# A change to a kernel

A Trainium2 kernel in raw Bass. Each change is traced through the code before it is run; then its result is given, and at the end why.

## The kernel

This version passes the check below. Parts that the changes do not touch are left out, as marked.

~~~python
import concourse.bass as bass
from concourse import mybir
from contextlib import ExitStack, contextmanager
def gps_layer_program(nc, x, row, col, weight, gnn_wT, gnn_b, qkv_wT, ln1_g, ln1_b, mix_w1T, mix_b1,
                      mix_w2T, mix_b2, ln2_g, ln2_b, router_w, router_b, exp_w1, exp_b1, exp_w2, exp_b2,
                      ffn_g, ffn_b, out, xg_dram):
    f32, bf16, i32, u32 = mybir.dt.float32, mybir.dt.bfloat16, mybir.dt.int32, mybir.dt.uint32
    f32r = mybir.dt.float32r
    ALU, ACT, AX = mybir.AluOpType, mybir.ActivationFunctionType, mybir.AxisListType
    P = 128
    N, C = out.shape
    TILES = x.shape[0] // P
    PAIRS = TILES // 2
    LAST = N - (TILES - 1) * P
    H, HD = 8, C // 8
    HH = H // 2
    CC = C // P
    EPS_ATTN, EPS_LN = 1e-6, 1e-5
    NE, FF = exp_w1.shape[0], exp_w1.shape[2]
    FJ = FF // P
    TOPK = 2
    CAPACITY = float(-(-N * 5 // (4 * NE)))
    EK = row.shape[1]
    GC = 13
    NG = EK // GC
    LC = 64
    assert NG * GC == EK and NG % 4 == 0 and TILES + GC + (TILES * (P - 1)) // P <= LC
    GS = 4
    SETS = NG // GS
    CH = GS * GC
    QS4, CQ = SETS // 2, 2 * CH
    assert CQ <= P and CH <= P // 2 and QS4 * TILES <= 512 and 2 * SETS * TILES + 2 * TILES <= 512
    HAND = 6
    HANDS = 3
    RC = HANDS * HAND
    ROUNDS = 2 * PAIRS
    SA = 3
    GA = SA * GS
    COLS_A = -(-(GA * GC * P - TILES * (P - 1)) // P)
    COLS = EK + TILES - 1
    STEPS_A, STEPS_B = 2 * TILES, TILES
    WIDE_A, WIDE_B = GA * STEPS_A, (NG - GA) * STEPS_B
    BIDS = -(-COLS // RC)
    HANDS_A = COLS_A // HAND
    PER = HAND // 2
    PAIRS_A = HANDS_A * PER
    LATER = NG - GA
    assert GA % 4 == 0 and COLS_A % HAND == 0 and COLS % 2 == 0 and COLS <= 512
    assert WIDE_A // 2 <= 512 and WIDE_B <= 512
    VE = P + HH
    NH = TOPK * FJ
    BLK = 2 * P
    UPS = 4
    NBLK = N // BLK
    EARLY = PAIRS // 2
    RIDE, RIDERS = 6, 9
    assert (RIDERS - 1) * RIDE < LAST <= RIDERS * RIDE and RIDERS + 1 < N // BLK
    assert NBLK == PAIRS and NBLK % 2 == 0 and NH == 8
    ctx = ExitStack()
    with ctx:
        def sb(name, shape, dt=f32):
            return scope.enter_context(nc.sbuf_tensor(name, shape, dt))
        def sem(name):
            return ctx.enter_context(nc.semaphore(name))
        scope = ctx
        X = sb("X", [P, TILES * C])
        XN = sb("XN", [P, TILES * C])
        XS = sb("XS", [P, 2, C])
        ST = sb("ST", [P, TILES * 6])
        MV = sb("MV", [P, TILES, 2])
        SD = sb("SD", [P, TILES])
        RS = sb("RS", [P, TILES])
        NM = sb("NM", [P, TILES])
        ROWC = sb("ROWC", [P, 5, C])
        B2R, L2G, L2B, FG, FB = (ROWC[:, n, :] for n in range(5))
        carrier = sb("carrier", [P, 1])
        eps_ln = sb("eps_ln", [P, 1])
        warm = sb("warm", [P, 1])
        ident = sb("ident", [P, P])
        iota = sb("iota", [P, P])
        iota_c = sb("iota_c", [P, COLS])
        ones = sb("ones", [P, P])
        onesb = sb("onesb", [P, P], bf16)
        before_me = sb("before_me", [P, P], bf16)
        zerosb = sb("zerosb", [P, P], bf16)
        zeros = sb("zeros", [P, P])
        RW = sb("RW", [P, CC, NE])
        RB = sb("RB", [1, NE])
        mhalf = sb("mhalf", [P, 1])
        scope = ctx.enter_context(ExitStack())
        until_ffn = scope
        XT = sb("XT", [P, CC, 2, P])
        XGS = sb("XGS", [P, 2, 2, C])
        QKVW = sb("QKVW", [P, CC, 3 * C])
        GW = sb("GW", [P, CC, C])
        L1G = sb("L1G", [P, CC])
        L1B = sb("L1B", [P, CC])
        GNB = sb("GNB", [P, C])
        B1C = sb("B1C", [P, CC])
        iota_i = sb("iota_i", [P, COLS], i32)
        local_p = sb("local_p", [P, 1])
        local_i = sb("local_i", [P, 1], i32)
        hmask = sb("hmask", [P, VE])
        BID = sb("BID", [1, BIDS, -(-RC // 4) * 4], i32)
        VX = sb("VX", [P, 2, CC, VE])
        ARENA = sb("ARENA", [P, 8464])
        def arena(at, *shape):
            n = 1
            for d in shape:
                n *= d
            flat = ARENA[:, at:at + n]
            if len(shape) == 1:
                return flat
            names = "abc"[:len(shape)]
            inner = {k: d for k, d in zip(names[1:], shape[1:])}
            return flat.rearrange(f"p ({' '.join(names)}) -> p {' '.join(names)}", **inner)
        WIDE = WIDE_A + WIDE_B
        EBIGF, EE = arena(0, EK), arena(EK, 2, WIDE)
        LB, DCB = arena(EK + 2 * WIDE, WIDE), arena(EK + 3 * WIDE, WIDE)
        CMP, F01 = arena(EK + 4 * WIDE, 2, COLS), arena(EK + 4 * WIDE + 2 * COLS, 2, SETS, TILES)
        OIB, ASB, LHB = arena(0, 2, GC, P), arena(3328, 2, GC, P), arena(6656, 2, GC, LC)
        RING, SEL = arena(0, RC, C), arena(4608, 2 * HAND, P)
        SW, SLO = arena(6144, COLS), arena(6144 + COLS, COLS)
        SPI, SLI, SIX = (arena(6144 + k * COLS, COLS).bitcast(i32) for k in (2, 3, 4))
        assert EK + 4 * WIDE + 2 * COLS + 2 * SETS * TILES <= 8464 and 6144 + 5 * COLS <= 8464 and RC * C <= 4608
        scope = ctx.enter_context(ExitStack())
        EROW = sb("EROW", [P, EK], i32)
        ECOL = sb("ECOL", [P, EK], i32)
        EW = sb("EW", [P, EK])
        EBI = sb("EBI", [P, EK], i32)
        EBF = sb("EBF", [P, EK], bf16)
        LANE = sb("LANE", [P, EK])
        LCOL = sb("LCOL", [P, EK])
        EPC = sb("EPC", [P, EK])
        ECOLF, EROWF = LCOL, LANE
        SLOT = sb("SLOT", [P, EK])
        SLOTI = EBI
        TMPI = sb("TMPI", [P, EK], i32)
        JMAP = sb("JMAP", [P, NG])
        JPAIR = sb("JPAIR", [P, NG // 2])
        OH = sb("OH", [P, TILES, EK], bf16)
        MT = sb("MT", [P, SETS, TILES, GC], bf16)
        SELJ = sb("SELJ", [P, GS, P], bf16)
        PRD = sb("PRD", [P, 2, TILES, GC])
        LHA = sb("LHA", [P, 2, GC, LC])
        OIA = sb("OIA", [P, 2, GC, P])
        GSW = sb("GSW", [P, GA // 2 + 2, P])
        GSP = sb("GSP", [P, GA // 2 + 2, P])
        OJ = sb("OJ", [P, 2, COLS])
        sort_scope = scope
        scope = ctx.enter_context(ExitStack())
        CNT = sb("CNT", [P, QS4, TILES], bf16)
        TRI = sb("TRI", [P, 6, P], bf16)
        PLACE = sb("PLACE", [P, GS, GC])
        MKF = sb("MKF", [P, GC])
        MK = sb("MK", [P, GC], bf16)
        J1 = sb("J1", [P, GS])
        RS8 = sb("RS8", [P, SETS, TILES])
        F01I = sb("F01I", [P, 2, SETS, TILES], i32)
        TCH = sb("TCH", [P, SETS, TILES])
        LINC = sb("LINC", [P, SETS, TILES])
        LOFF = sb("LOFF", [P, SETS, TILES])
        LREL = sb("LREL", [P, SETS, TILES])
        S0 = sb("S0", [P, SETS, TILES])
        S0I = sb("S0I", [P, SETS, TILES], i32)
        TP = sb("TP", [P, SETS, TILES], bf16)
        DC = sb("DC", [P, SETS, TILES])
        DCA = sb("DCA", [P, SA, TILES])
        DD = sb("DD", [P, SETS - SA, TILES])
        L2 = sb("L2", [P, SA, 2, TILES])
        D2 = sb("D2", [P, SA, 2, TILES])
        CBF = sb("CBF", [P, 1, TILES])
        BW = sb("BW", [P, 1])
        NBI = sb("NBI", [P, 2, TILES], i32)
        NBF = sb("NBF", [P, 2, TILES])
        CBI = sb("CBI", [P, 2, TILES])
        CB = sb("CB", [P, 2, TILES])
        CBD = sb("CBD", [P, 2, TILES])
        CBP = sb("CBP", [P, 2])
        scope.close()
        scope = sort_scope
        ASA = sb("ASA", [P, 2, GC, P])
        scope.close()
        scope = until_ffn
        W1 = sb("W1", [P, CC, C])
        W2 = sb("W2", [P, CC, C])
        QT = sb("QT", [P, CC, TILES * P])
        NK = sb("NK", [P, 2, C])
        EXK = sb("EXK", [P, 2, C])
        KS = sb("KS", [P, 2, C])
        NQ = sb("NQ", [P, CC, 2 * P])
        QR = sb("QR", [P, CC, 2 * P])
        KR = sb("KR", [P, 2, C])
        EQ = sb("EQ", [P, CC, 2 * P])
        KVM = sb("KVM", [P, CC, VE])
        DEN = sb("DEN", [P, 2, H])
        RZ = sb("RZ", [P, 2, H])
        TX = sb("TX", [P, 2, C])
        TN = sb("TN", [P, 2, C])
        NM2 = sb("NM2", [P, 2])
        ST2 = sb("ST2", [P, 2, 2, 6])
        MV2 = sb("MV2", [P, 2, 2, 2])
        SD2 = sb("SD2", [P, 2, 2])
        RS2 = sb("RS2", [P, 2, 2])
        HS = sb("HS", [P, CC, 2, P])
        apart = sb("apart", [P, 400])
        FB1A = sb("FB1A", [P, NE, FJ])
        FW1A = sb("FW1A", [P, NE, CC, FF])
        scope.close()
        scope = ctx
        QH = sb("QH", [P, CC, (TILES - 1) * P + RIDERS * RIDE], f32r)
        QL = sb("QL", [P, CC, (TILES - 1) * P + RIDERS * RIDE], f32r)
        MEANR = sb("MEANR", [P, C])
        NMS = sb("NMS", [P, 1])
        MEAN = sb("MEAN", [P, CC])
        R = sb("R", [1, 12, NE])
        RI = sb("RI", [1, NE], u32)
        WB = sb("WB", [P, TOPK])
        W1H = sb("W1H", [P, TOPK, CC, FF], f32r)
        W1L = sb("W1L", [P, TOPK, CC, FF], f32r)
        FB1 = sb("FB1", [P, TOPK, FJ])
        FB2 = sb("FB2", [P, TOPK, C])
        B2C = sb("B2C", [P, C])
        HF = sb("HF", [P, UPS, BLK + RIDE])
        Y = sb("Y", [P, 2, C])
        YN = sb("YN", [P, 2, C])
        YO = sb("YO", [P, 2, C])
        ST3 = sb("ST3", [P, 2, 6])
        MV3 = sb("MV3", [P, 2, 2])
        VE3 = sb("VE3", [P, 2])
        RS3 = sb("RS3", [P, 2])
        scope = ctx.enter_context(ExitStack())
        FW2 = sb("FW2", [P, NH, C])
        HFH0 = sb("HFH0", [P, NH, BLK + RIDE], f32r)
        HFL0 = sb("HFL0", [P, NH, BLK + RIDE], f32r)
        W2H = sb("W2H", [P, NH, C], f32r)
        W2L = sb("W2L", [P, NH, C], f32r)
        HFH = [HFH0, sb("HFH1", [P, NH, BLK + RIDE], f32r)]
        HFL = [HFL0, sb("HFL1", [P, NH, BLK + RIDE], f32r)]
        ENDH = sb("ENDH", [P, NH, RIDERS * RIDE], f32r)
        ENDL = sb("ENDL", [P, NH, RIDERS * RIDE], f32r)
        bank = [ctx.enter_context(nc.psum_tensor(f"bank{n}", [P, 512], f32)) for n in range(8)]
        x_in = [sem(f"x_in{n}") for n in range(2)]
        w_in = sem("w_in")
        w12_in = sem("w12_in")
        epc_ready = sem("epc_ready")
        parts_ready = sem("parts_ready")
        gw_in = sem("gw_in")
        e_in = sem("e_in")
        iota_ready = sem("iota_ready")
        ones_ready = sem("ones_ready")
        pool_const = sem("pool_const")
        dve_const = sem("dve_const")
        stats_done = sem("stats_done")
        aggr_done = sem("aggr_done")
        std_ready = sem("std_ready")
        rstd_ready = sem("rstd_ready")
        xn_ready = sem("xn_ready")
        tp_done = [sem(f"tp_done{s}") for s in range(2)]
        xt_ready = [sem(f"xt_ready{s}") for s in range(2)]
        g_done = [sem(f"g_done{s}") for s in range(2)]
        xg_evac = [sem(f"xg_evac{s}") for s in range(2)]
        xg_out = [sem(f"xg_out{s}") for s in range(2)]
        dve_step = sem("dve_step")
        act_step = sem("act_step")
        pool_step = sem("pool_step")
        oh_made = sem("oh_made")
        counted = sem("counted")
        cnt_ready = sem("cnt_ready")
        prefix_done = sem("prefix_done")
        tp_ready = sem("tp_ready")
        m_ready = sem("m_ready")
        dd_ready = sem("dd_ready")
        ee_ready = sem("ee_ready")
        el_done = sem("el_done")
        lb_ready = sem("lb_ready")
        ed_done = sem("ed_done")
        ed_read = sem("ed_read")
        rank_done = [sem(f"rank_done{s}") for s in range(2)]
        rank_read = [sem(f"rank_read{s}") for s in range(2)]
        bid_cmp = sem("bid_cmp")
        bid_sum = sem("bid_sum")
        bid_ready = sem("bid_ready")
        lh_ready = sem("lh_ready")
        as_ready = sem("as_ready")
        ap_ready = sem("ap_ready")
        oi_ready = [sem(f"oi_ready{s}") for s in range(4)]
        grp_done = sem("grp_done")
        gs_ready = [sem(f"gs_ready{j}") for j in range(2)]
        oj_ready = [sem(f"oj_ready{j}") for j in range(2)]
        placed = [sem(f"placed{j}") for j in range(2)]
        lanes_ready = sem("lanes_ready")
        table_done = sem("table_done")
        slots_ready = sem("slots_ready")
        x_biased = sem("x_biased")
        gathered = [sem(f"gathered{h}") for h in range(HANDS)]
        sel_ready = sem("sel_ready")
        chunk_mm = [sem(f"chunk_mm{s}") for s in range(2)]
        x_added = sem("x_added")
        a_tp = sem("a_tp")
        a_xt = sem("a_xt")
        kv_done = [sem(f"kv_done{s}") for s in range(2)]
        nk_ready = sem("nk_ready")
        ek_ready = sem("ek_ready")
        ks_ready = sem("ks_ready")
        kvacc_done = sem("kvacc_done")
        q_done = sem("q_done")
        nq_ready = sem("nq_ready")
        eq_ready = sem("eq_ready")
        qt_ready = sem("qt_ready")
        kv_summed = sem("kv_summed")
        kvm_ready = sem("kvm_ready")
        t_done = sem("t_done")
        var1 = sem("var1")
        sd1 = sem("sd1")
        nm1 = sem("nm1")
        x1_ready = sem("x1_ready")
        x1tp = sem("x1tp")
        x1t = sem("x1t")
        h_done = sem("h_done")
        hs_ready = sem("hs_ready")
        y_done = sem("y_done")
        y_used = sem("y_used")
        var2 = sem("var2")
        sd2 = sem("sd2")
        b_done = sem("b_done")
        f_stats = sem("f_stats")
        f_var = sem("f_var")
        f_sd = sem("f_sd")
        f_rstd = sem("f_rstd")
        f_xn = sem("f_xn")
        f_tp = sem("f_tp")
        f_qh = sem("f_qh")
        f_ql = sem("f_ql")
        nm_summed = sem("nm_summed")
        mean_done = sem("mean_done")
        mean_ready = sem("mean_ready")
        mean_turned = sem("mean_turned")
        mean_col = sem("mean_col")
        logits_done = sem("logits_done")
        r_shift = sem("r_shift")
        r_exp = sem("r_exp")
        topi_ready = sem("topi_ready")
        topw_ready = sem("topw_ready")
        wb_done = sem("wb_done")
        up_in = sem("up_in")
        down_in = sem("down_in")
        b2_in = sem("b2_in")
        fb1_ready = sem("fb1_ready")
        w2_scaled = sem("w2_scaled")
        up_done = sem("up_done")
        gelu_done = sem("gelu_done")
        end_high = sem("end_high")
        end_low = sem("end_low")
        hl_ready = sem("hl_ready")
        down_done = [sem(f"down_done{s}") for s in range(2)]
        y_read = [sem(f"y_read{s}") for s in range(2)]
        w1_split = sem("w1_split")
        b2_ready = sem("b2_ready")
        res_ready = sem("res_ready")
        v3_ready = sem("v3_ready")
        rs3_ready = sem("rs3_ready")
        yo_ready = [sem(f"yo_ready{s}") for s in range(2)]
        out_done = [sem(f"out_done{s}") for s in range(2)]
        WEIGHTS_IN = 16 * 12
        block = ctx.enter_context(nc.Block())
        def tile(t):
            return bass.ds(t * C, C)
        def toks(t, n=P):
            return bass.ds(t * P, n)
        X_PARTS = ((0, TILES // 2), (TILES // 2, TILES))
        BATCHES = ((0, 12), (12, TILES))
        AHEAD = 8
        EL_AFTER, LB_AFTER, ED_AFTER, BID_AFTER = (16, 16, 18), (17, 17, 19), (19, 20, 23), 24
        RANKS_FROM = 12
        EARLY_RANKS = (GA + 4) // 2
        ROOT_AFTER = 7
        W_PS = (NG - 4) * GC
        assert P + W_PS <= 512
        STEP_PAIRS = (PAIRS_A - PER) // LATER
        assert RC // 2 > PAIRS_A - STEP_PAIRS * LATER >= PER
        B_PAIRS = 7
        B_FIRST = COLS // 2 - 12 - B_PAIRS * PAIRS
        def a_at(i):
            return PAIRS_A + (B_FIRST - PAIRS_A) * i // PAIRS
        assert all(a_at(i + 1) - a_at(i) >= 4 for i in range(PAIRS))
        def b_at(i):
            return B_FIRST + B_PAIRS * i
        TURNS = list(range(AHEAD)) + [TILES - 1] + list(range(AHEAD, TILES - 1))
        def place_of(t):
            return TURNS.index(t)
        def turned_tile(t):
            n = place_of(t)
            return bank[n if n < 4 else 6 + n % 2][:, 0:C]
        def rides(b):
            return 1 <= b <= RIDERS
        def width_of(b):
            return BLK + RIDE if rides(b) else BLK
        def block_at(b):
            return b * BLK + RIDE * min(max(b - 1, 0), RIDERS)
        def turned_into(q, t):
            if t < TILES - 1:
                return q[:, :, bass.ds(block_at(t // 2) + t % 2 * P, P)]
            return q[:, :, block_at(1):block_at(RIDERS + 1)].rearrange("p c (b w) -> p c b w", w=BLK + RIDE)[:, :, :, BLK:BLK + RIDE]
        def turned_from(t):
            turned = turned_tile(t).rearrange("p (c n) -> p c n", n=P)
            if t < TILES - 1:
                return turned
            return turned[:, :, 0:RIDERS * RIDE].rearrange("p c (b w) -> p c b w", w=RIDE)
        def batch_of(t):
            return next(n for n, (lo, hi) in enumerate(BATCHES) if lo <= t < hi)
        def with_block(b):
            return [t for t in (AHEAD + 2 * b, AHEAD + 2 * b + 1) if t < TILES - 1]
        iota_ps, ew_ps = bank[4][:, 0:P], bank[4][:, P:P + W_PS]
        def before(G):
            return G - 4 if G < GA else G - 2
        def turn(G):
            return G % 4 if G < GA else G % 2
        def buffer_of(a, b, G):
            return (a if turn(G) < 2 else b)[:, turn(G) % 2, :, :]
        def weighed(G):
            return G // 2 + 1 if G < GA else GA // 2 + G - GA + 1
        def moved(G):
            return 2 * (G // 4) + G % 2 + 1
        def upto(n):
            return STEP_PAIRS * n
        PIECES = ((0, WIDE_A // 2), (WIDE_A // 2, WIDE_A), (WIDE_A, WIDE))
        def piece_bank(n, k):
            return bank[6 + (3 * n + k) % 2]
        def held(G):
            return G // 2 if G < GA else GA // 2 + G // 2 % 2
        def pair_bank(pair):
            return bank[(2 if pair < PAIRS_A else 6) + pair % 2]
        def per_chunk(m, G, n):
            return m[:, G * GC:(G + 1) * GC].rearrange("p (k o) -> p k o", o=1).to_broadcast([P, GC, n])
        def per_row(n):
            return iota_ps[:, 0:n].rearrange("p (o m) -> p o m", o=1).to_broadcast([P, GC, n])
        class Chain:
            def __init__(self, eng, s):
                self.eng, self.s, self.n, self.local = eng, s, 0, 0
            def mark(self, ins):
                ins.then_inc(self.s, 1)
                self.n = self.n + 1
                self.local += 1
            def settle(self):
                self.eng.wait_ge(self.s, self.n)
            def link(self, ins):
                self.mark(ins)
                self.settle()
            @contextmanager
            def loop(self, trips, per, first=0):
                base = self.n
                with self.eng.Fori(first, first + trips) as i:
                    self.n, self.local = i * per + (base - first * per), 0
                    yield i
                    assert self.local == per, (self.local, per)
                self.n = base + trips * per
        @block.sync
        def _(sp):
            sp.dma_start(EROW[:, :], row).then_inc(e_in, 16)
            sp.dma_start(ECOL[:, :], col).then_inc(e_in, 16)
            sp.dma_start(EW[:, :], weight).then_inc(e_in, 16)
            for n, (lo, hi) in enumerate(X_PARTS):
                sp.dma_start(X[:, lo * C:hi * C].rearrange("p (t c) -> p t c", c=C),
                             x[lo * P:hi * P, :].rearrange("(t p) c -> p t c", p=P)).then_inc(x_in[n], 16)
            sp.dma_start(GW[:, :, :], gnn_wT.rearrange("(c p) o -> p c o", p=P)).then_inc(gw_in, 16)
            sp.dma_start(QKVW[:, :, :], qkv_wT.rearrange("(c p) o -> p c o", p=P)).then_inc(w_in, 16)
            sp.dma_start(L1G[:, :], ln1_g).then_inc(w_in, 16)
            sp.dma_start(L1B[:, :], ln1_b).then_inc(w_in, 16)
            for dst, src in ((B2R, mix_b2), (L2G, ln2_g), (L2B, ln2_b),
                             (FG, ffn_g), (FB, ffn_b), (GNB[:, :], gnn_b)):
                sp.dma_start(dst, src.to_broadcast([P, C])).then_inc(w_in, 16)
            sp.dma_start(B1C[:, :], mix_b1).then_inc(w_in, 16)
            sp.dma_start(RW[:, :, :], router_w.rearrange("(c p) o -> p c o", p=P)).then_inc(w_in, 16)
            sp.dma_start(RB[:, :], router_b).then_inc(w_in, 16)
            def store_xg(h, q, n=2):
                for s in range(n):
                    sp.wait_ge(xg_evac[s], 2 * h + (q + 1))
                sp.dma_start(xg_dram[bass.ds((4 * h + 2 * q) * P, n * P), :].rearrange("(t p) c -> p t c", p=P),
                             XGS[:, q, 0:n, :]).then_inc(xg_out[q], 16)
            with sp.Fori(0, PAIRS // 2) as h:
                store_xg(h, 0)
                store_xg(h, 1)
            store_xg(PAIRS // 2, 0, n=1)
            sp.wait_ge(slots_ready, 2)
            sp.dma_start(W1[:, :, :], mix_w1T.rearrange("(c p) o -> p c o", p=P)).then_inc(w12_in, 16)
            sp.dma_start(W2[:, :, :], mix_w2T.rearrange("(c p) o -> p c o", p=P)).then_inc(w12_in, 16)
            sp.dma_start(FB1A[:, :, :], exp_b1.rearrange("e p j -> p e j")).then_inc(up_in, 16)
            for e in range(NE):
                sp.wait_ge(chunk_mm[0], PAIRS_A // 2 + 1 + (e + 1) * (RC // 2))
                sp.dma_start(FW1A[:, e, :, :], exp_w1[e, :, :].rearrange("(c p) f -> p c f", p=P)).then_inc(up_in, 16)
            sp.wait_ge(topi_ready, 1)
            chosen = [sp.value_load(RI[0:1, e:e + 1], min_val=0, max_val=NE - 1) for e in range(TOPK)]
            for e, v in enumerate(chosen):
                sp.dma_start(FW2[:, e * FJ:(e + 1) * FJ, :], exp_w2[bass.ds(v, 1), :, :].rearrange("e (j p) d -> p (e j) d", p=P)).then_inc(down_in, 16)
            for e, v in enumerate(chosen):
                sp.dma_start(FB2[:, e, :], exp_b2[bass.ds(v, 1), :].to_broadcast([P, C])).then_inc(b2_in, 16)
            def store_out(b, s, rows=P):
                sp.wait_ge(yo_ready[s], b + 1)
                sp.dma_start(out[bass.ds((2 * b + s) * P, rows), :], YO[0:rows, s, :]).then_inc(out_done[s], 16)
            with sp.Fori(0, NBLK) as b:
                store_out(b, 0)
                store_out(b, 1)
            store_out(NBLK, 0, LAST)
            for s in range(2):
                sp.wait_ge(out_done[s], 16 * (NBLK + (s == 0)))
        @block.gpsimd
        def _(pool):
            chain = Chain(pool, pool_step)
            chain.mark(pool.iota(iota_i[:, :], pattern=[[1, COLS]], base=0, channel_multiplier=0))
            chain.mark(pool.iota(local_i[:, :], pattern=[[0, 1]], base=0, channel_multiplier=1))
            chain.settle()
            pool.tensor_copy(iota[:, :], iota_i[:, 0:P]).then_inc(iota_ready, 1)
            pool.memset(onesb[:, :], 1.0)
            pool.memset(zerosb[:, :], 0.0).then_inc(ones_ready, 1)
            for m in (ident, ones, zeros, before_me, hmask):
                chain.mark(pool.memset(m[:, :], 0.0 if m.name in ("ident", "zeros") else 1.0))
            chain.mark(pool.memset(TRI[:, :, :], 1.0))
            chain.mark(pool.memset(RS8[:, :, :], 1.0))
            chain.mark(pool.memset(eps_ln[:, :], EPS_LN))
            chain.mark(pool.memset(mhalf[:, :], -0.5))
            chain.mark(pool.memset(VX[:, :, :, :], 1.0))
            chain.settle()
            chain.mark(pool.affine_select(out=ident[:, :], in_=ident[:, :], compare_op=ALU.not_equal, fill=1.0,
                                          base=0, pattern=[[-1, P]], channel_multiplier=1))
            chain.mark(pool.affine_select(out=before_me[:, :], in_=before_me[:, :], compare_op=ALU.is_ge, fill=0.0,
                                          base=-1, pattern=[[1, P]], channel_multiplier=-1))
            for base, cm, hs in ((0, 1, -HD), (HD - 1, -1, HD)):
                chain.link(pool.affine_select(out=hmask[:, 0:P].rearrange("p (h d) -> p h d", d=HD),
                                              in_=hmask[:, 0:P].rearrange("p (h d) -> p h d", d=HD),
                                              compare_op=ALU.is_ge, fill=0.0, base=base,
                                              pattern=[[hs, HH], [0, HD]], channel_multiplier=cm))
                chain.link(pool.affine_select(out=hmask[:, P:VE], in_=hmask[:, P:VE],
                                              compare_op=ALU.is_ge, fill=0.0, base=base,
                                              pattern=[[hs, HH]], channel_multiplier=cm))
            chain.mark(pool.memset(RS8[:, :, 0:1], 0.0))
            for h in range(2):
                halves = TRI[:, h, :].rearrange("p (u c) -> p u c", u=2)
                chain.mark(pool.affine_select(out=halves, in_=halves, compare_op=ALU.is_ge, fill=0.0,
                                              base=h * CH - 1, pattern=[[0, 2], [1, P // 2]], channel_multiplier=-1))
                for kind in range(2):
                    for u in range(2):
                        groups = TRI[:, 2 * (kind + 1) + h, u * P // 2:u * P // 2 + CH].rearrange("p (j k) -> p j k", k=GC)
                        chain.mark(pool.affine_select(out=groups, in_=groups, compare_op=ALU.is_ge, fill=0.0,
                                                      base=h * CH + kind * GC - 1, pattern=[[GC, GS], [0, GC]],
                                                      channel_multiplier=-1))
            chain.settle()
            pool.tensor_copy(iota_c[:, :], iota_i[:, :]).then_inc(pool_const, 1)
            def rank_table(n):
                pool.tensor_tensor(MT[:, n, :, :], TP[:, n, :].rearrange("p (b o) -> p b o", o=1).to_broadcast([P, TILES, GC]),
                                   MK[:, :].rearrange("p (o k) -> p o k", o=1).to_broadcast([P, TILES, GC]), ALU.mult).then_inc(m_ready, 1)
            pool.wait_ge(tp_ready, 1)
            for n in range(SETS):
                rank_table(n)
            pool.wait_ge(parts_ready, 1)
            chain.link(pool.tensor_tensor(EPC[:, :], ECOLF[:, :], EROWF[:, :], ALU.add))
            pool.tensor_tensor(EPC[:, :], EPC[:, :], EBIGF[:, :], ALU.add).then_inc(epc_ready, 1)
            pool.wait_ge(dd_ready, 1)
            def spread_rows(n, m, sets, width, lo, hi):
                shape = [P // 2, sets, GS, width]
                first_chunk = PLACE[0:P // 2, :, 0:1].rearrange("p (o j) k -> p o j k", o=1).to_broadcast(shape)
                pool.tensor_tensor(EE[0:P // 2, n, lo:hi].rearrange("p (s j b) -> p s j b", s=sets, j=GS),
                                   m.rearrange("p s (o b) -> p s o b", o=1).to_broadcast(shape),
                                   first_chunk, ALU.mult).then_inc(ee_ready, 1)
            for n, (first, later) in enumerate(((L2, LOFF[0:P // 2, SA:SETS, :]), (D2, DD[0:P // 2, :, :]))):
                spread_rows(n, first[0:P // 2, :, :, :].rearrange("p s h b -> p s (h b)"), SA, STEPS_A, 0, WIDE_A)
                spread_rows(n, later, SETS - SA, STEPS_B, WIDE_A, WIDE)
            pool.wait_ge(w_in, WEIGHTS_IN)
            chain.link(pool.tensor_tensor(L2B, L2B, GNB[:, :], ALU.add))
            for t in range(TILES):
                pool.wait_ge(xn_ready, t + 1)
                pool.tensor_tensor(X[:, tile(t)], X[:, tile(t)], L2B, ALU.add).then_inc(x_biased, 1)
            def group_columns(G):
                pool.wait_ge(lh_ready, G + 1)
                if before(G) >= 0:
                    pool.wait_ge(grp_done, before(G) + 1)
                lh, into = buffer_of(LHA, LHB, G), buffer_of(ASA, ASB, G)
                made = pool.tensor_tensor(into[:, :, LC:2 * LC], lh, per_chunk(EPC, G, LC), ALU.mult)
                if G < GA and G % 2:
                    made = pool.tensor_tensor(into[:, :, 0:LC], lh, per_chunk(EW, G, LC), ALU.mult)
                made.then_inc(ap_ready, 1)
            def gather(c):
                r, at = divmod(c, RC)
                k = at % HAND
                if r and k % 2 == 0:
                    pair = (c - RC) // 2
                    pool.wait_ge(chunk_mm[pair % 2], pair // 2 + 1)
                pool.indirect_dma_start(RING[:, at, :], None, xg_dram,
                                        bass.IndirectOffsetOnAxis(ap=SIX[:, c:c + 1], axis=0)
                                        ).then_inc(gathered[at // HAND], 16)
            pool.wait_ge(epc_ready, 1)
            for G in range(GA + 1):
                group_columns(G)
            pool.wait_ge(slots_ready, 1)
            pool.wait_ge(xg_out[0], 16 * (PAIRS // 2 + 1))
            pool.wait_ge(xg_out[1], 16 * (PAIRS // 2))
            issued = 0
            for n in range(LATER):
                so_far = min(COLS_A, 2 * upto(n + 1) + 8)
                for c in range(issued, so_far):
                    gather(c)
                issued = so_far
                if n + 1 < LATER:
                    group_columns(GA + n + 1)
            for c in range(issued, COLS_A):
                gather(c)
            pool.wait_ge(slots_ready, 2)
            for c in range(COLS_A, COLS):
                gather(c)
            def residuals(t):
                pool.wait_ge(f_tp, place_of(t) + 1)
                pool.tensor_tensor(XN[:, tile(t)], XN[:, tile(t)], B2C[:, :], ALU.add).then_inc(res_ready, 1)
                pool.tensor_tensor(X[:, tile(t)], X[:, tile(t)], FB, ALU.add).then_inc(res_ready, 1)
            def rstd3(n, s):
                pool.wait_ge(v3_ready, n + 1)
                pool.tensor_tensor(RS3[:, s:s + 1], VE3[:, s:s + 1], mhalf[:, :], ALU.pow).then_inc(rs3_ready, 1)
            def collect(b):
                at = slice((b - 1) * RIDE, b * RIDE)
                pool.wait_ge(hl_ready, b * NH + NH)
                pool.tensor_copy(ENDH[:, :, at], HFH[b % 2][:, :, BLK:BLK + RIDE]).then_inc(end_high, 1)
                pool.tensor_copy(ENDL[:, :, at], HFL[b % 2][:, :, BLK:BLK + RIDE]).then_inc(end_low, 1)
            pool.wait_ge(b2_ready, 1)
            pool.wait_ge(mean_done, 1)
            residuals(0)
            residuals(1)
            collect(1)
            for t in range(2, TILES):
                residuals(t)
                rstd3(t - 2, t % 2)
                if t % 2 and rides(t // 2 + 1):
                    collect(t // 2 + 1)
            rstd3(TILES - 2, 1)
            rstd3(TILES - 1, 0)
        @block.scalar
        def _(act):
            act.wait_ge(pool_const, 1)
            act.activation(warm[0:1, 0:1], eps_ln[0:1, 0:1], ACT.Sqrt)
            act.wait_ge(e_in, 48)
            act.activation(ECOLF[:, :], ECOL[:, :], ACT.Copy, scale=float(P))
            act.copy(EROWF[:, :], EROW[:, :])
            act.wait_ge(oh_made, 1)
            act.activation(EBIGF[:, :], EBF[:, :], ACT.Copy, scale=-float(P)).then_inc(parts_ready, 1)
            act.wait_ge(counted, 1)
            act.copy(CNT[0:CQ, :, :], bank[6][0:CQ, 0:QS4 * TILES].rearrange("p (s b) -> p s b", b=TILES)).then_inc(cnt_ready, 1)
            def x_deviations(n):
                lo, hi = X_PARTS[n]
                act.wait_ge(aggr_done, n + 1)
                act.activation(SD[:, lo:hi], MV[:, lo:hi, 1], ACT.Sqrt, bias=eps_ln[:, 0:1]).then_inc(std_ready, 1)
            def normalise(t):
                act.wait_ge(rstd_ready, 1 if t < X_PARTS[1][0] else 2)
                act.activation(XN[:, tile(t)], X[:, tile(t)], ACT.Identity, bias=NM[:, t:t + 1],
                               scale=RS[:, t:t + 1]).then_inc(xn_ready, 1)
            def xg_evacuate(t):
                h, rest = divmod(t, 4)
                q, s = divmod(rest, 2)
                act.wait_ge(g_done[s], t // 2 + 1)
                act.wait_ge(xg_out[q], h * 16)
                act.copy(XGS[:, q, s, :], bank[1 + s][:, 0:C]).then_inc(xg_evac[s], 1)
            def xg_tile(t):
                s = t % 2
                act.wait_ge(tp_done[s], t // 2 + 1)
                act.wait_ge(g_done[s], t // 2)
                act.copy(XT[:, :, s, :], bank[3 * s][:, 0:C].rearrange("p (c n) -> p c n", n=P)).then_inc(xt_ready[s], 1)
                if t >= 2:
                    xg_evacuate(t - 2)
                if t + 2 < TILES:
                    normalise(t + 2)
            x_deviations(0)
            normalise(0)
            normalise(1)
            for t in range(TILES):
                xg_tile(t)
                if t == ROOT_AFTER:
                    x_deviations(1)
                for k, (lo, hi) in enumerate(PIECES):
                    if t == LB_AFTER[k]:
                        act.wait_ge(el_done, k + 1)
                        act.copy(LB[:, lo:hi], piece_bank(0, k)[:, 0:hi - lo]).then_inc(lb_ready, 1)
            xg_evacuate(TILES - 2)
            xg_evacuate(TILES - 1)
            chain = Chain(act, act_step)
            act.wait_ge(lanes_ready, 1)
            def lanes(G):
                if before(G) >= 0:
                    act.wait_ge(grp_done, before(G) + 1)
                into = buffer_of(OIA, OIB, G)
                for k in range(GC):
                    ins = act.activation(into[:, k, :], iota[:, :], ACT.Abs, scale=-1.0, bias=LANE[:, G * GC + k:G * GC + k + 1])
                chain.link(ins)
                act.activation(into, into, ACT.Relu, scale=-1.0, bias=ones[:, 0:1]).then_inc(oi_ready[G % 4], 1)
            def evacuate(G):
                u = G % 2
                act.wait_ge(grp_done, G + 1)
                if G >= GA + 4:
                    act.wait_ge(placed[1], GA // 4 + (G - GA) // 2 - 1)
                act.copy(GSW[u * LC:(u + 1) * LC, held(G), :], bank[turn(G)][0:LC, 0:P])
                act.copy(GSP[u * LC:(u + 1) * LC, held(G), :], bank[turn(G)][LC:2 * LC, 0:P]).then_inc(gs_ready[G // 2 % 2], 1)
            lanes(4)
            for G in range(0, GA, 2):
                evacuate(G)
                evacuate(G + 1)
                if G + 6 < GA:
                    lanes(G + 6)
            for n in range(LATER):
                G = GA + n
                if G % 4 == 0:
                    act.wait_ge(lanes_ready, n // 4 + 1)
                if n >= 2:
                    evacuate(G - 2)
                lanes(G)
            evacuate(NG - 2)
            evacuate(NG - 1)
            for s in range(2):
                act.wait_ge(g_done[s], PAIRS + (s == 0))
            def loop_a(i, slots):
                m = len(slots)
                act.wait_ge(a_tp, i + 1)
                if i:
                    act.wait_ge(q_done, i)
                act.copy(XT[:, :, 0:m, :], bank[0][:, 0:m * C].rearrange("p (s c n) -> p c s n", c=CC, n=P)).then_inc(a_xt, 1)
                if i:
                    act.wait_ge(ks_ready, i)
                    act.wait_ge(kvacc_done, i)
                for s in slots:
# ... lines 725 to 744 left out
            def b_std(i, slots, m, var, sd):
                act.wait_ge(var, i + 1)
                act.activation(SD2[:, m, 0:len(slots)], MV2[:, m, 0:len(slots), 1], ACT.Sqrt, bias=eps_ln[:, 0:1]).then_inc(sd, 1)
# ... lines 748 to 792 left out
            def ffn_deviation(n):
                lo, hi = BATCHES[n]
                act.wait_ge(f_var, n + 1)
                act.activation(SD[:, lo:hi], MV[:, lo:hi, 1], ACT.Sqrt, bias=eps_ln[:, 0:1]).then_inc(f_sd, 1)
            def ffn_normalise(ts):
                for t in ts:
                    act.wait_ge(f_rstd, batch_of(t) + 1)
                    act.activation(XN[:, tile(t)], X[:, tile(t)], ACT.Identity, bias=NM[:, t:t + 1],
                                   scale=RS[:, t:t + 1]).then_inc(f_xn, 1)
            def ffn_high(ts):
                for t in ts:
                    act.wait_ge(f_tp, place_of(t) + 1)
                    act.copy(turned_into(QH, t), turned_from(t)).then_inc(f_qh, 1)
            def router_exp(n, width):
                act.wait_ge(r_shift, n + 1)
                act.activation(R[0:1, 11, 0:width], R[0:1, 10, 0:width], ACT.Exp).then_inc(r_exp, 1)
# ... lines 809 to 844 left out
        def _(dve):
            chain = Chain(dve, dve_step)
            V = nc.vector
            def bcast(ap, shape):
                return ap.to_broadcast(shape)
            def settle_for_aggr():
                chain.settle()
                V.memset(carrier[0:1, 0:1], 0.0)
# ... lines 853 to 863 left out
            def tile_statistics(t, done):
                V.bn_stats(ST[:, bass.ds(t * 6, 6)], X[:, tile(t)]).then_inc(done, 1)
# ... lines 866 to 878 left out
            def x_statistics(n):
                lo, hi = X_PARTS[n]
                dve.wait_ge(x_in[n], 16)
                for t in range(lo, hi):
                    tile_statistics(t, stats_done)
                dve.wait_ge(stats_done, hi)
                mean_and_variance(lo, hi).then_inc(aggr_done, 1)
                chain.settle()
            def x_scales(n):
                lo, hi = X_PARTS[n]
                dve.wait_ge(aggr_done, n + 1)
                dve.wait_ge(std_ready, n + 1)
                chain.link(V.reciprocal(RS[:, lo:hi], SD[:, lo:hi]))
                V.scalar_tensor_tensor(out=NM[:, lo:hi], in0=MV[:, lo:hi, 0], scalar=-1.0, in1=RS[:, lo:hi],
                                       op0=ALU.mult, op1=ALU.mult).then_inc(rstd_ready, 1)
# ... lines 894 to 1005 left out
            def local_columns(G):
                of = before(G)
                if of >= 0:
                    dve.wait_ge(ap_ready, of + 1)
                    if of % 2 == 0 or of >= GA:
                        dve.wait_ge(as_ready, weighed(of))
                V.tensor_tensor(buffer_of(LHA, LHB, G), per_row(LC), per_chunk(LCOL, G, LC), ALU.is_equal).then_inc(lh_ready, 1)
            def edge_lanes(G):
                if before(G) >= 0:
                    dve.wait_ge(grp_done, before(G) + 1)
                V.tensor_tensor(buffer_of(OIA, OIB, G), per_row(P), per_chunk(LANE, G, P), ALU.is_equal).then_inc(oi_ready[G % 4], 1)
# ... lines 1017 to 1025 left out
            def columns_of(G, j, lo, hi, earlier):
                dve.wait_ge(placed[j], earlier)
                V.tensor_scalar(OJ[:, j, lo:hi], iota_c[:, lo:hi], JPAIR[:, G // 2:G // 2 + 1], None, ALU.is_equal).then_inc(oj_ready[j], 1)
            def pair_columns(G):
                if G < GA:
                    columns_of(G, G // 2 % 2, 0, COLS_A, G // 4)
                else:
                    columns_of(G, 1, COLS_A, COLS, GA // 4 + (G - GA) // 2)
            def late_columns(m):
                columns_of(2 * m, 0, COLS_A, COLS, GA // 4 + m)
            def table(n, lo, hi):
                at = slice(lo, hi)
# ... lines 1038 to 1072 left out
            def targets(r, cols=RC):
                _, base = nc.values_load_multi_w_load_instructions(
                    BID[0:1, bass.ds(r, 1), 0:cols].rearrange("p a c -> p (a c)"), engines=[mybir.EngineType.DVE],
                    min_val=0, max_val=(TILES - 1) * C,
                    skip_runtime_bounds_check_because="BID counts the buckets whose first column is at or before the "
                    "column, less one: the first bucket starts at column 0, so it lies in 0 .. TILES - 1, times C")
                return base
            def select(t, k):
                at = bass.ds(t * HAND + k, 1)
                ins = V.tensor_scalar(SEL[:, t % 2 * HAND + k, :], iota[:, :], SLO[:, at], SW[:, at], ALU.is_equal, ALU.mult)
                if k == HAND - 1 or t * HAND + k == COLS - 1:
                    ins.then_inc(sel_ready, 1)
# ... lines 1085 to 1101 left out
            def first_hands(t):
                for h in (t, t + 1):
                    for k in range(HAND):
                        select(h, k)
            column_buckets()
            table(1, 0, COLS_A)
            first_hands(0)
            dve.wait_ge(x_biased, TILES)
            for n in range(LATER):
                G = GA + n
# ... lines 1112 to 1123 left out
                elif n < GA:
                    late_columns(n // 2)
            table(2, COLS_A, COLS)
            columns(upto(LATER - 1), PAIRS_A)
            first_hands(HANDS_A)
# ... lines 1129 to 1158 left out
            def aggregate(m, slots, var):
                for s in slots:
                    ins = V.bn_aggr(MV2[:, m, s, :], ST2[:, m, s, :])
                ins.then_inc(var, 1)
# ... lines 1163 to 1180 left out
            def b_x1(i, slots):
                n = len(slots)
                dve.wait_ge(sd1, i + 1)
                chain.link(V.reciprocal(RS2[:, 0, 0:n], SD2[:, 0, 0:n]))
                V.scalar_tensor_tensor(out=NM2[:, 0:n], in0=MV2[:, 0, 0:n, 0], scalar=-1.0, in1=RS2[:, 0, 0:n],
                                       op0=ALU.mult, op1=ALU.mult).then_inc(nm1, 1)
            def b_out(i, slots):
# ... lines 1188 to 1191 left out
                for s in slots:
                    ins = V.scalar_tensor_tensor(out=TN[:, s, :], in0=bank[3 + s][:, 0:C], scalar=MV2[:, 1, s, 0:1],
                                                 in1=L2G, op0=ALU.subtract, op1=ALU.mult)
                ins.then_inc(y_used, 1)
            def b_update(i, slots, p):
# ... lines 1197 to 1239 left out
            def batch_statistics(lo, hi):
                for t in range(lo, hi):
                    tile_statistics(t, f_stats)
            def batch_variance(n):
                lo, hi = BATCHES[n]
                dve.wait_ge(f_stats, hi)
                mean_and_variance(lo, hi).then_inc(f_var, 1)
            def batch_rstd(n):
                lo, hi = BATCHES[n]
                dve.wait_ge(f_sd, n + 1)
                chain.link(V.reciprocal(RS[:, lo:hi], SD[:, lo:hi]))
                V.scalar_tensor_tensor(out=NM[:, lo:hi], in0=MV[:, lo:hi, 0], scalar=-1.0, in1=RS[:, lo:hi],
                                       op0=ALU.mult, op1=ALU.mult).then_inc(f_rstd, 1)
            def low_parts(ts):
                for t in ts:
                    dve.wait_ge(f_qh, place_of(t) + 1)
                    V.tensor_tensor(turned_into(QL, t), turned_from(t), turned_into(QH, t).bitcast(f32), ALU.subtract).then_inc(f_ql, 1)
# ... lines 1257 to 1279 left out
            def over_sum(dst, width, n):
                dve.wait_ge(r_exp, n)
                chain.link(V.tensor_reduce(R[0:1, 1, 1:2], R[0:1, 11, 0:width], AX.X, ALU.add))
                chain.link(V.reciprocal(R[0:1, 1, 2:3], R[0:1, 1, 1:2]))
                return V.tensor_scalar(dst, R[0:1, 11, 0:width], R[0:1, 1, 2:3], None, ALU.mult)
# ... lines 1285 to 1297 left out
            def high_w1(e, lo=0, hi=FF):
                w1 = FW1A[:, bass.ds(chosen[e], 1), :, lo:hi].rearrange("p e c f -> p (e c) f")
                chain.mark(V.tensor_copy(W1H[:, e, :, lo:hi], w1))
            def low_w1(e, lo=0, hi=FF):
                w1 = FW1A[:, bass.ds(chosen[e], 1), :, lo:hi].rearrange("p e c f -> p (e c) f")
                return V.tensor_tensor(W1L[:, e, :, lo:hi], w1, W1H[:, e, :, lo:hi].bitcast(f32), ALU.subtract)
# ... lines 1304 to 1327 left out
            def mix_b2():
                dve.wait_ge(b2_in, 16 * TOPK)
                chain.link(V.tensor_scalar(B2C[:, :], FB2[:, 0, :], WB[:, 0:1], None, ALU.mult))
                V.scalar_tensor_tensor(out=B2C[:, :], in0=FB2[:, 1, :], scalar=WB[:, 1:2], in1=B2C[:, :],
                                       op0=ALU.mult, op1=ALU.add).then_inc(b2_ready, 1)
            def split_hidden(b, par, ns):
                width = width_of(b)
                for n in ns:
                    s = n % UPS
                    dve.wait_ge(gelu_done, b * NH + (n + 1))
                    V.tensor_tensor(HFL[par][:, n, 0:width], HF[:, s, 0:width], HFH[par][:, n, 0:width].bitcast(f32),
                                    ALU.subtract).then_inc(hl_ready, 1)
# ... lines 1340 to 1348 left out
            def out_norm(b, s):
                chain.mark(V.scalar_tensor_tensor(out=YN[:, s, :], in0=Y[:, s, :], scalar=MV3[:, s, 0:1], in1=FG,
                                                  op0=ALU.subtract, op1=ALU.mult))
                dve.wait_ge(rs3_ready, 2 * b + (s + 1))
# ... lines 1353 to 1386 left out
        def _(pe):
            T = nc.tensor
            def transpose_tile(into, src):
                for c in range(CC):
                    ins = T.transpose(into[:, c * P:(c + 1) * P], src[:, c * P:(c + 1) * P], ident[:, :])
                return ins
# ... lines 1393 to 1403 left out
            def transpose_xn(t):
                s = t % 2
                pe.wait_ge(xn_ready, t + 1)
                pe.wait_ge(xt_ready[s], t // 2)
                transpose_tile(bank[3 * s], XN[:, tile(t)]).then_inc(tp_done[s], 1)
# ... lines 1409 to 1441 left out
            def rank(g):
                pe.wait_ge(m_ready, 2 * g // GS + 1)
                for s in range(2):
                    G = 2 * g + s
# ... lines 1446 to 1450 left out
            def late_rank(q):
                G = 2 * EARLY_RANKS + q
                pe.wait_ge(m_ready, G // GS + 1)
                pe.wait_ge(rank_read[1], EARLY_RANKS + q)
                ps = bank[5][:, 0:TILES * GC]
                T.matmul(ps, before_me[:, :], OH[:, :, G * GC:(G + 1) * GC], start=True, stop=False)
                T.matmul(ps, SELJ[:, G % GS, :], MT[:, G // GS, :, :], start=False, stop=True).then_inc(rank_done[1], 1)
# ... lines 1458 to 1465 left out
            def bucket_of_columns():
                pe.wait_ge(bid_cmp, 2)
                pe.wait_ge(rank_read[1], EARLY_RANKS)
                T.matmul(bank[5][0:1, 0:COLS], ones[0:TILES, 0:1], CMP[0:TILES, 0, :], start=True, stop=False)
                T.matmul(bank[5][0:1, 0:COLS], BW[0:TILES, 0:1], CMP[0:TILES, 1, :], start=False, stop=True).then_inc(bid_sum, 1)
# ... lines 1471 to 1500 left out
            def place_in(G, j, lo, hi, made):
                pe.wait_ge(gs_ready[G // 2 % 2], moved(G + 1))
                pe.wait_ge(oj_ready[j], made)
                at = held(G)
                T.matmul(bank[6][:, lo:hi], GSW[:, at, :], OJ[:, j, lo:hi], start=False, stop=False, skip_group_check=True)
                T.matmul(bank[7][:, lo:hi], GSP[:, at, :], OJ[:, j, lo:hi], start=False, stop=False, skip_group_check=True).then_inc(placed[j], 1)
            def place(G):
                if G < GA:
                    place_in(G, G // 2 % 2, 0, COLS_A, G // 4 + 1)
                else:
                    place_in(G, 1, COLS_A, COLS, GA // 4 + (G - GA) // 2 + 1)
            def place_late(m):
                place_in(2 * m, 0, COLS_A, COLS, GA // 4 + m + 1)
            def open_table(lo, hi):
                for n in range(2):
                    T.matmul(bank[6 + n][:, lo:hi], zeros[:, :], iota_c[:, lo:hi], start=True, stop=False)
            def close_table(lo, hi):
                for n in range(2):
                    ins = T.matmul(bank[6 + n][:, lo:hi], zeros[:, :], iota_c[:, lo:hi], start=False, stop=True)
                ins.then_inc(table_done, 1)
            def pairs(lo, hi):
                for pair in range(lo, hi):
# ... lines 1523 to 1533 left out
                    ins.then_inc(chunk_mm[pair % 2], 1)
            open_table(0, COLS_A)
            for n in range(2):
                pe.wait_ge(xg_evac[n], PAIRS + (n == 0))
# ... lines 1538 to 1541 left out
            place(GA - 2)
            close_table(0, COLS_A)
            pe.wait_ge(bid_ready, 1)
            late_rank(0)
            pe.wait_ge(slots_ready, 1)
            open_table(COLS_A, COLS)
            for n in range(LATER):
                G = GA + n
# ... lines 1550 to 1558 left out
            place(NG - 2)
            close_table(COLS_A, COLS)
            pairs(upto(LATER - 1), PAIRS_A)
            pe.wait_ge(w_in, WEIGHTS_IN)
# ... lines 1563 to 1565 left out
            def a_transpose(i, slots):
                if i:
                    pe.wait_ge(a_xt, i)
                for s in slots:
                    ins = transpose_tile(bank[0][:, s * C:(s + 1) * C], XN[:, tile(2 * i + s)])
                ins.then_inc(a_tp, 1)
# ... lines 1572 to 1587 left out
            def a_outer(i, slots, rows=P):
                pe.wait_ge(ks_ready, i + 1)
                for s in slots:
                    for c in range(CC):
                        ins = T.matmul(bank[4][:, c * VE:(c + 1) * VE], KS[0:rows, s, c * P:(c + 1) * P], VX[0:rows, s, c, :],
                                       start=False, stop=False, skip_group_check=True)
                ins.then_inc(kvacc_done, 1)
# ... lines 1595 to 1611 left out
            def b_attend(i, slots):
                if i:
                    pe.wait_ge(var1, i)
                for s in slots:
                    for c in range(CC):
                        ins = T.matmul(bank[1 + s][:, c * VE:(c + 1) * VE], QT[:, c, toks(2 * i + s)], KVM[:, c, :], start=True, stop=True)
                ins.then_inc(t_done, 1)
            def b_transpose(i, slots):
                if i:
                    pe.wait_ge(x1t, i)
                pe.wait_ge(x1_ready, i + 1)
                for s in slots:
                    ins = transpose_tile(bank[0][:, s * C:(s + 1) * C], XS[:, s, :])
                ins.then_inc(x1tp, 1)
# ... lines 1626 to 1675 left out
            def ffn_transpose(ts):
                for t in ts:
                    n = place_of(t)
                    pe.wait_ge(f_xn, n + 1)
                    if n >= 6:
                        pe.wait_ge(f_ql, n - 1)
                    transpose_tile(turned_tile(t), XN[:, tile(t)]).then_inc(f_tp, 1)
            def scaled_sum(n):
                lo, hi = BATCHES[n]
                pe.wait_ge(f_rstd, n + 1)
                for t in range(lo, hi):
                    rows, at = P if t < TILES - 1 else LAST, t % 4 * 32
                    T.matmul(bank[4][at:at + 1, 0:C], RS[0:rows, t:t + 1], X[0:rows, tile(t)], start=False, stop=False,
                             skip_group_check=True)
            def stay_busy(into, times):
                for _ in range(times):
                    T.matmul(into[:, 0:COLS], zeros[:, :], iota_c[:, :], start=True, stop=True)
# ... lines 1693 to 1710 left out
            def products(into, pairs):
                terms = [term for lh, ll, rh, rl in pairs for term in ((ll, rh), (lh, rl), (lh, rh))]
                for m, (left, right) in enumerate(terms):
                    ins = T.matmul(into, left, right, start=(m == 0), stop=(m == len(terms) - 1))
                return ins
# ... lines 1716 to 1732 left out
            def down_end():
                pe.wait_ge(end_high, RIDERS)
                pe.wait_ge(end_low, RIDERS)
                pe.wait_ge(y_read[0], NBLK)
                products(bank[4][0:LAST, 0:C], [(ENDH[:, n, 0:LAST], ENDL[:, n, 0:LAST], W2H[:, n, :], W2L[:, n, :])
                                                for n in range(NH)]).then_inc(down_done[0], 1)
            def ups(b, ns):
                for n in ns:
                    up(b, n)
# ... lines 1742 to 1763 left out
def kernel(**inputs):
# ... lines 1765 to 1774 left out
    def edges(a):
        flat = _np.zeros(128 * chunks, a.dtype)
        flat[:n_edges] = a
        return flat.reshape(128, chunks)
# ... lines 1779 to 1796 left out
    for name, a in laid.items():
        a = _np.ascontiguousarray(a)
        arrays[f"in_{name}"] = a
        args.append(nc.dram_tensor(f"in_{name}", a.shape, _mybir.dt.from_np(a.dtype), kind="ExternalInput").ap())
    f32 = _mybir.dt.float32
    args.append(nc.dram_tensor("out_0", (n, c), f32, kind="ExternalOutput").ap())
    args.append(nc.dram_tensor("xg_rows", (tiles * 128, c), f32, kind="Internal").ap())
# ... lines 1804 to 1807 left out
~~~

## The check

Each version is built for the chip and then run in the instruction-level simulator with its race detector on. The run must end, and the outputs must be finite and agree with the reference within bounds. A version can fail by a data race, a semaphore race, a deadlock, NaN or inf, wrong values, a read of memory that it has not written, or a refusal by the build. The simulator fills memory that was never written with NaN and refuses most reads of bytes that still belong to an earlier tile.

## Change 1, to the kernel above

~~~diff
--- before.py
+++ after.py
@@ -204,6 +204,7 @@
         RS2 = sb("RS2", [P, 2, 2])
         HS = sb("HS", [P, CC, 2, P])
         apart = sb("apart", [P, 400])
+        rest = sb("rest", [P, C])
         FB1A = sb("FB1A", [P, NE, FJ])
         FW1A = sb("FW1A", [P, NE, CC, FF])
         scope.close()
@@ -380,6 +381,7 @@
         STEP_PAIRS = (PAIRS_A - PER) // LATER
         assert RC // 2 > PAIRS_A - STEP_PAIRS * LATER >= PER
         B_PAIRS = 7
+        BREATH = 8
         B_FIRST = COLS // 2 - 12 - B_PAIRS * PAIRS
         def a_at(i):
             return PAIRS_A + (B_FIRST - PAIRS_A) * i // PAIRS
@@ -606,6 +608,9 @@
                 gather(c)
             pool.wait_ge(slots_ready, 2)
             for c in range(COLS_A, COLS):
+                if (c - COLS_A) % BREATH == 0:
+                    chain.settle()
+                    chain.mark(pool.tensor_tensor(rest[:, :], L2G, FG, ALU.add))
                 gather(c)
             def residuals(t):
                 pool.wait_ge(f_tp, place_of(t) + 1)
~~~

### Trace

1. The diff, hunk by hunk.
 - `rest = sb("rest", [P, C])` is a new SBUF buffer in `until_ffn`, after `apart`; it moves `FB1A` and `FW1A` up by C floats.
 - `BREATH = 8` is a Python constant.
 - In the gather loop over `COLS_A..COLS`, every eighth trip adds `chain.settle()` and a Pool add that reads `L2G` and `FG`, writes `rest` and increments `pool_step`.

2. Sizes. `bank[0][:, 0:m * C]` with two slots fits 512, and `ROWC`, `QH` and the tile layout agree with C=256, CC=2. `BID_AFTER` 24 and the LC assertion give TILES=25. W_PS and the SETS limit fit NG=32, so EK=416, COLS=440, GA=12, COLS_A=132. NH=8 gives FF=512. NE is not printed; 8 is assumed, and it moves the small buffers only slightly.

3. Does it fit? Permanent buffers take about 16,039 floats, and `until_ffn` through `ARENA` takes 13,912, ending at 29,951. `W1` through `apart` take 13,282, so `rest` is 43,233 to 43,489. `FB1A` is 32 and `FW1A` 8,192, ending at 51,713 floats, or 206,852 bytes. That is below the sort scope's own top (29,951+22,654=52,605 floats, 210,420 bytes) and below about 208 KiB. Space closes.

4. Legality. Pool adds two fp32 SBUF inputs into an fp32 SBUF output, all starting at partition 0, with no PSUM. The operands are `L2G` and `FG`, loaded under `w_in`. Pool has already passed `pool.wait_ge(w_in, WEIGHTS_IN)`, and twelve DMAs make 192. The reads are of written data.

5. Who held the bytes of `rest` before? In the sort scope, offset 13,282 lies in `OIA` (13,070 to 16,398). Could Pool write while PE still reads a group? The first add is at c=132, after `pool.wait_ge(slots_ready, 2)`. The second table follows `close_table(COLS_A, COLS)`, which PE issues after its groups. `FB1A` used these very bytes behind the same wait. This side closes on that wait.

6. The moved `FW1A` still lies over `OIA`, `GSW`, `GSP`, `OJ` and `ASA`, all dead by the same point. Its later neighbours in the FFN scope are `W2H`, `W2L`, `HFH1`, `HFL1`, `ENDH` and `ENDL`. At its top it covers more of `ENDL`, which `collect` writes after `hl_ready`, behind the splits on the Vector queue. The lower edge moves away from the start of `W2H`. No new order is needed there from the printed lines.

7. The semaphore. `pool_step` is incremented and awaited by Pool alone in the printed lines. Trips: c=132 settles all earlier marks, then adds; c=140 settles the first add, then writes `rest` again; a middle trip c=284 does the same; the last is (436-132)=304, a multiple of 8. Write-after-write is ordered by each settle, and no cycle arises, since each awaited increment belongs to an instruction already issued.

8. The last add at c=436 has no settle after it. What follows on Pool is `gather(436)` to `gather(439)`, then `pool.wait_ge(b2_ready, 1)`. Who takes the bytes next? Counted from 16,039, `QH` to `HFL0` end at 26,585, so `W2H` spans 42,624 to 44,672 in absolute floats. `rest` at 43,233 to 43,489 is inside `W2H`, in its slices n=2 and n=3.

9. Does anything order that add before the `W2H` write? `scale_w2` is left out, so its waits are not known. A path needs an increment that proves the add complete. The add's own `pool_step` is never awaited again. The Pool increments after it are `res_ready`, `rs3_ready`, `end_high` and `end_low`, all after `b2_ready`. `rs3_ready` waits on `v3_ready`, and the two `end` ones on `hl_ready`, both late. `res_ready` is tied to the residuals, not to `W2H`, which the first down-projection needs.

10. Could the gathers carry the order? `gathered` shows that those DMAs landed. The Trainium skill states that a Pool instruction's completion gates only what waits on its semaphore, and that program order does not hold back the next one across Q7 cores. A DMA issued behind the add does not prove the add complete. In simulated time the distance is long, but distance is not an order.

11. Weighing. Space, legality, first read, old tenant and semaphore counts close. The riskiest access is the unawaited write of `rest` at c=436 against the next tenant `W2H`; no printed line closes it, though unseen `scale_w2` waits, or a detector that carries Pool order through a DMA, would. The values would stay right, since `rest` is never read. Forecast: a data race between the last Pool write and the reuse of its bytes, held with moderate confidence.

Verdict before the run: it fails with a data race (chance of passing: 45 in 100).

### Result

The version failed with a data race.

~~~text
RaceCondition: Single-core race (core 0)
WRITE(W2H) without proper synchronization with prior op WRITE(rest) which is Pool instruction #591, but this WRITE is only synchronized with Pool instructions through #582.
Prior Instruction I-2011 :  PL TensorTensor wait:S[pool_step]>=69 out=[dt.float32@rest_set:[[256, 128], [1, 256]]] in=[dt.float32@ROWC_set+256:[[1280, 128], [1, 256]], dt.float32@ROWC_set+768:[[1280, 128], [1, 256]]] op=AluOpType.add  update:S[pool_step]++1
Current Instruction I-9525 : DVE TensorCopy wait:S[dve_step]>=273 out=[dt.float32r@W2H_set:[[2048, 128], [1, 2048]]] in=[dt.float32@FW2_set:[[2048, 128], [1, 2048]]]  update:S[dve_step]++1
~~~

## Trying a fix

Steps 8 and 9 found this. Pool #591 waits for `pool_step` 69, so it is the add at c=436; nine instructions earlier, #582 is the add at c=428. The DVE `W2H` write needs #591's completion, so the add must be awaited before `gather(436)` carries Pool's progress onward.

~~~diff
--- before.py
+++ after.py
@@ -611,5 +611,5 @@
                 if (c - COLS_A) % BREATH == 0:
                     chain.settle()
-                    chain.mark(pool.tensor_tensor(rest[:, :], L2G, FG, ALU.add))
+                    chain.link(pool.tensor_tensor(rest[:, :], L2G, FG, ALU.add))
                 gather(c)
             def residuals(t):
~~~

Each add is now awaited before its gather, so `gather(436)` is issued after `pool_step` reaches 70. The known order through #582 most likely came through the last gathers' `gathered` increments, and the same path should now carry #591. No count or size changes, and Pool awaits only an add already issued. The remaining risk is that the order to DVE travels through unprinted waits, or that moved `FW1A` hides another conflict. Chance of passing: 90 in 100.

The patched version passed the check.

The run confirms that awaiting the add at c = 436 before `gather(436)` gives the `W2H` write its order; it was not run on a chip. The patch cures the fault and keeps every add. It gives up the overlap of each add with its following gathers, where only the last add needed the wait, and the `chain.settle()` left above is now redundant. The try said that the add must be awaited before `gather(436)`, which is too strict: any wait that orders the add before the `W2H` write would do, such as one ahead of a later increment that the Vector engine's order rests on. That `gathered` carries the order rests on left-out waits, as the forecast allowed.

## Why change 1 failed

The rule comes from the message: the new writer of reused bytes must be synchronized with the old writer. Before the change no Pool add wrote these bytes in the second gather loop. `FB1A` and `FW1A` held them, and the splits of `FW1A` and the TensorCopy into `W2H` are on the Vector queue. On a chip a late add would overwrite weights in `W2H`, but the long distance makes actual harm unclear (not run).

The trace in hindsight. The forecast was right. Steps 8 to 10 decided it: last add unawaited, bytes inside `W2H`, gathers issued without a wait on the add no proof of its completion. Step 9 rested on the left-out `scale_w2`; the message settles that doubt. The patched version waits for the add before the gather behind it, and passes.

Step 11, "The values would stay right, since `rest` is never read", is false: an add landing after the TensorCopy overwrites part of `W2H`, which `down_end` multiplies. Step 5, "`FB1A` used these very bytes", is false: with NE = 8, `FB1A` held 32 of the 256 floats, `FW1A` the other 224. Step 2, "the LC assertion give TILES=25", is loose: 26 + 13 + 25 = 64 meets it too, and `NBLK == PAIRS and NBLK % 2 == 0` excludes 26. NE = 8 was assumed there.

To carry over. When a repeated write to a scratch buffer is awaited only by the next trip, check the last trip: if the buffer's scope closes and its bytes are reused, find the wait that orders that last write before the new tenant's first write.
